# A change to a kernel

A Trainium2 kernel in raw Bass. Each change is traced through the code before it is run; then its result is given, and at the end why.

## The inputs

From the reference program:

~~~python
kernel_name = 'mk_cond_seq_d2_seqx_r2_d6ee20'
~~~

The reference program's inputs, by name, type and shape:

~~~text
x: float32 [4, 1024, 512]
cond_1024: float32 [4, 512]
mask_BxSxSx11_ik0: int32 [4, 1024, 1024, 11]
L0_cond_W_self: float32 [512, 1024]
L0_cond_b_self: float32 [512]
L0_cond_w_bias: float32 [11]
L0_cond_b_bias: float32 []
L0_cond_Wq: float32 [2, 512, 512]
L0_cond_bq: float32 [2, 512]
L0_cond_Wk: float32 [2, 512, 512]
L0_cond_bk: float32 [2, 512]
L0_cond_Wout: float32 [2, 16, 32, 512]
L0_cond_bout: float32 [2, 512]
L1_cond_W_mod: float32 [512, 3072]
L1_cond_b_mod: float32 [3072]
L1_cond_W_qkv: float32 [512, 3072]
L1_cond_W_out: float32 [1024, 512]
L1_cond_b_out: float32 [512]
L1_cond_W1: float32 [512, 2048]
L1_cond_b1: float32 [2048]
L1_cond_W2: float32 [2048, 512]
L1_cond_b2: float32 [512]
~~~

## The kernel

This version passes the check below. Parts that the changes do not touch are left out, as marked.

~~~python
import numpy as np
import concourse.bass as bass
from concourse import mybir
from collections import namedtuple
from contextlib import ExitStack
F32, F32R, I32 = mybir.dt.float32, mybir.dt.float32r, mybir.dt.int32
ACT = mybir.ActivationFunctionType
ALU = mybir.AluOpType
AX = mybir.AxisListType
P = 128
B, S, F = 4, 1024, 512
KC = F // P
BT = S // P
GT = 512 // P
# ... lines 15 to 23 left out
PAIRS = H1 // 2
MLP = 2048
EPS = 1e-5
def ring(ctx, nc, name, n, shape, dt):
    return [ctx.enter_context(nc.sbuf_tensor(f"{name}{i}", shape, dt)) for i in range(n)]
def over_raw(ctx, nc, name, shape, top=False):
    if top:
        raw = ctx.enter_context(nc.sbuf_tensor(name + "_raw", shape, F32, side="right"))
        return raw, nc.alloc_sbuf_tensor_at(name + "_rest", shape, F32R, offset=nc.sbuf_top)
    raw = ctx.enter_context(nc.sbuf_tensor(name + "_raw", shape, F32))
# ... lines 34 to 57 left out
def high(o, first, last=None):
    return o.high[:, first:last or first + 1]
def rest(o, first, last=None):
    return taken(o.rest_a, o.rest_b, first, last or first + 1)
def raw(o, first, last=None):
# ... lines 63 to 77 left out
def sems(ctx, nc, prefix, names):
    handles = [nc.alloc_semaphore(prefix + "_" + n) for n in names.split()]
    def clear():
        numbers = sorted(h.num for h in handles)
        for low in [n for n in numbers if n - 1 not in numbers]:
            high = low
            while high in numbers:
                high += 1
            nc.gpsimd.sem_clear(range(low, high))
        for h in handles:
            nc.release_semaphore(h)
    ctx.callback(clear)
    return handles
# ... lines 91 to 108 left out
def table_rows(queue, b, c4, bd, cg, pn, tab_in):
    for part in range(2):
        for r, row in enumerate((b, B)):
            dst = c4[2 * part + r:2 * part + r + 1, :].bitcast(F32)
# ... lines 113 to 123 left out
def graph_tables(nc, block, chain, first, place, t, ident, mod_t, gates, gp, cg, pn):
    GC = B * 4 * M0
    NT = 4
# ... lines 127 to 138 left out
    with ExitStack() as ctx:
# ... lines 140 to 433 left out
        def _(dve):
# ... lines 435 to 473 left out
            for d in range(2):
                dve.wait_ge(cg_done, d + 1)
                dst = cgs[:].rearrange("r (b h d m) -> r h d b m", b=B, h=H0 // NT, d=2)
# ... lines 477 to 481 left out
            for n in range(8 * KC):
# ... lines 483 to 486 left out
                dst = slice(4 * (j % 4), 4 * (j % 4) + 4)
# ... lines 488 to 539 left out
def graph_attention(nc, block, chain, first, tables_end, t, ident, mod_t, gp, cg, pn, y, w, x_first, norm, y1, w2):
# ... lines 541 to 553 left out
    with ExitStack() as ctx:
# ... lines 555 to 565 left out
        st, mv, ve, half, rstd = norm
# ... lines 567 to 583 left out
        wqk_in, w2_in, w_scaled, w_sums, w_high, w_rest = sems(chain, nc, "graph", "wqk_in w2_in w_scaled w_sums w_high w_rest")
        (rows_in, half_set, stats_done, aggr_done, var_ready, rstd_ready, z_done, zt_done, xm_done, xb_sums, xb_high, xb_rest, y1_in) = sems(
            chain, nc, "graph", "rows_in half_set stats_done aggr_done var_ready rstd_ready z_done zt_done xm_done xb_sums xb_high xb_rest y1_in")
        y_out = sems(chain, nc, "graph", " ".join("y_out%d" % i for i in range(2)))
# ... lines 588 to 606 left out
        def _(sp):
            def store(k):
                sp.wait_ge(y_done, k + 1)
                sp.dma_start(y[k * P:(k + 1) * P, :], yo[k % 2][:]).then_inc(y_out[k % 2], 16)
# ... lines 611 to 666 left out
        def _(act):
# ... lines 668 to 694 left out
            def modulate(n):
                act.wait_ge(zt_done, n + 1)
                for c in range(KC):
                    dst = raw(x_first, (0, 3, 1, 2)[c // 2 * 2 + n // 2])[:, 0, c % 2, n % 2 * P:(n % 2 + 1) * P]
# ... lines 699 to 820 left out
        def _(dve):
# ... lines 822 to 833 left out
            def x_rest(k):
# ... lines 835 to 927 left out
def norm_statistics(dve, rows, stats, mean_var, var_eps, sem, base, var_ready, loaded=()):
# ... lines 929 to 940 left out
def projections(nc, block, chain, t, ident, mod_t, y, q_t, k_t, v_n, xs, pair0, place, base_operands, norm, graph):
    NG = B * S // 512
    NQ = NG * PAIRS // 2
    NV = NG * 2
# ... lines 945 to 948 left out
    st, mv, ve, half, rstd = norm
    with ExitStack() as ctx:
# ... lines 951 to 954 left out
        x_first, w_first, w2_raw, y1 = base_operands
# ... lines 956 to 977 left out
        p_a, p_b, p_d, p_e = pm
        PRODUCTS = ((0, 0, p_a, True), (5, 5, p_b, True), (4, 3, p_d, True), (6, 4, p_e, True),
                    (1, 1, p_a, False), (2, 2, p_d, False), (3, 6, p_e, False))
        m_done, copies, sums, stats_done, var_ready, rstd_ready, w3_in, wv_in, xs_out, pair_in, pair_rounded = sems(
# ... lines 982 to 984 left out
        out_done = [sems(chain, nc, "proj", " ".join("out%d%d" % (u, n) for n in range(4))) for u in range(2)]
        z_done, t_done, xm_done = graph.z_done, graph.zt_done, graph.xm_done
        w_sums, w_high, w_rest = graph.w_sums, graph.w_high, graph.w_rest
        x_sums, x_high, x_rest = graph.xb_sums, graph.xb_high, graph.xb_rest
# ... lines 989 to 995 left out
        def _(sp):
# ... lines 997 to 1018 left out
            def store(v, quad):
                src = slots[v % 2][quad]
                ab, half_ = quad // 2, quad % 2
                if v < NQ:
                    g, p = divmod(v, PAIRS // 2)
                    b, col = g // 2, g % 2 * 512 + half_ * 256
                    dst = (q_t, k_t)[ab][b * PAIRS + 2 * p:b * PAIRS + 2 * p + 2, :, col:col + 256].rearrange("a p n -> p a n")
                    src = src[:].rearrange("p (a n) -> p a n", n=256)
                else:
                    g, s = V_TILES[(v - NQ) // 2], (v - NQ) % 2
                    b, row = g // 2, g % 2 * 512 + half_ * 256 + s * P
                    dst = v_n[b * PAIRS + 4 * ab:b * PAIRS + 4 * ab + 4, row:row + P, :].rearrange("a p d -> p a d")
                    src = src[:].rearrange("p (a d) -> p a d", d=P)
                sp.dma_start(dst, src).then_inc(out_done[v % 2][quad], 16)
# ... lines 1033 to 1068 left out
        def _(act):
            def modulate(g, n):
                r = g * GT + n
                act.wait_ge(t_done, r + 1)
                for c in range(KC):
                    dst = raw(x[g % 2], (0, 3, 1, 2)[c // 2 * 2 + n // 2])[:, 0, c % 2, n % 2 * P:(n % 2 + 1) * P]
# ... lines 1075 to 1077 left out
            def high_w(p, m):
                act.wait_ge(w_sums, 4 * p + 4)
                act.copy(flat(w[p].high[:, GROUPS[m][0]:GROUPS[m][1]]), flat(raw(w[p], *GROUPS[m]))).then_inc(w_high, 1)
            def high_x(g, m):
                act.wait_ge(x_sums, 4 * g + 4)
                act.copy(flat(x[g % 2].high[:, GROUPS[m][0]:GROUPS[m][1]]), flat(raw(x[g % 2], *GROUPS[m]))).then_inc(x_high, 1)
# ... lines 1084 to 1200 left out
        def _(dve):
            def stats(g, n):
                if n == 0:
                    dve.wait_ge(y_in[(g + 1) % 2], 16 * (1 + (g - 1) // 2))
                dve.bn_stats(st[:, n, :], yt[g % 2][:, n, :]).then_inc(stats_done, 1)
# ... lines 1206 to 1214 left out
            def normed(g, n):
                r = g * GT + n
                if n == 0:
                    dve.wait_ge(rstd_ready, g)
                if n >= 2:
                    dve.wait_ge(t_done, r - 1)
                dve.tensor_scalar(z[n % 2][:], yt[g % 2][:, n, :], mv[:, n, 0:1], rstd[:, n:n + 1],
                                  ALU.subtract, ALU.mult).then_inc(z_done, 1)
            def rest_w(p, m):
                dve.wait_ge(w_high, 4 * p + m + 1)
                dve.tensor_tensor(flat(rest(w[p], *GROUPS[m])), flat(raw(w[p], *GROUPS[m])), flat(high(w[p], *GROUPS[m])),
                                  ALU.subtract).then_inc(w_rest, 1)
            def rest_x(g, m):
                o = x[g % 2]
                dve.wait_ge(x_high, 4 * g + m + 1)
                dve.tensor_tensor(flat(rest(o, *GROUPS[m])), flat(raw(o, *GROUPS[m])), flat(high(o, *GROUPS[m])),
                                  ALU.subtract).then_inc(x_rest, 1)
# ... lines 1232 to 1235 left out
            def w_sum(p, n):
                block_sum(dve, w[p], SUMS_W, n, w_sums, 4 * p)
            def x_sum(g, n):
                if n == 0:
                    dve.wait_ge(xm_done, GT * (g + 1))
                block_sum(dve, x[g % 2], SUMS_X, n, x_sums, 4 * g)
# ... lines 1242 to 1254 left out
            def beside(v, step):
                g, p = divmod(v, PAIRS // 2)
                at_ = (p, step)
# ... lines 1258 to 1353 left out
def attention(nc, block, chain, t, ident, q_t, k_t, v_n, pair0, inv, o_t, wo, wo_raw, o_first, o_first_raw, last_ot, last_rb):
    STEPS = 2 * (S // P)
    QB = 4
    NP = B * PAIRS
# ... lines 1358 to 1363 left out
    def more(i, k):
        return k < TS or not (isinstance(i, int) and i == LAST)
    with ExitStack() as ctx:
# ... lines 1367 to 1395 left out
        def _(sp):
# ... lines 1397 to 1418 left out
            def store(p, u):
                spread(p, u)
                sp.wait_ge(o_scaled, p + 1)
                sp.dma_start(o_t[bass.ds(p, 1), :, :].rearrange("a d n -> d (a n)"), ot[u][:]).then_inc(o_stored, 16)
                sp.wait_ge(o_stored, 16 * p + 16)
                sp.sem_inc(o_free, 1)
# ... lines 1425 to 1493 left out
        def _(act):
# ... lines 1495 to 1500 left out
            def empty(i, k):
                dst, src = moved(0, i, k, act)
# ... lines 1503 to 1575 left out
        def _(dve):
# ... lines 1577 to 1593 left out
            def empty(i, k):
                dst, src = moved(1, i, k, dve)
                dve.tensor_copy(dst, src).then_inc(t_out[1], 1)
            def pair_step(i, k):
                for j in (k, k + 1):
                    if more(i, j + 2):
# ... lines 1600 to 1607 left out
            dve.sem_inc(t_out[1], 2)
            dve.memset(ri[:], 0.0).then_inc(ri_clear, 1)
            dve.wait_ge(ri_clear, 1)
            maximum(0, 0)
            maximum(1, 1)
            for k in range(0, TS, 2):
# ... lines 1614 to 1620 stand in the diff
    NG = 2 * B
    NP = B * PAIRS
    BLOCKS = 4 * NP
    STEPS = 16 * NP
    RB = 7
# ... lines 1626 to 1628 left out
    with ExitStack() as ctx:
# ... lines 1630 to 1638 left out
        bias = ring(ctx, nc, "c_bias", 2, [P, F], F32)
        z = over(nc, "c_z", x_first.place, 0, [P, GT, F], F32)
        y1 = over(nc, "d_y1", base, 86016, [P, GT, F], F32)
        st, mv, ve, half, rstd = norm
        po = banks(ctx, nc, "c_po", RB)
# ... lines 1644 to 1651 stand in the diff
        @block.sync
        def _(sp):
            def load_o(g):
                b, hf = g // 2, g % 2
                sp.dma_start(ot[:], o_t[b * PAIRS:(b + 1) * PAIRS, :, hf * 512:(hf + 1) * 512].rearrange("c p n -> p c n")
# ... lines 1657 to 1672 left out
            sp.wait_ge(att.o_scaled, NP)
            sp.dma_start(o_t[NP - 1], last_ot[:]).then_inc(att.o_stored, 16)
            for g in range(NG):
# ... lines 1676 to 1694 left out
                else:
# ... lines 1696 to 1702 left out
                    for n in range(GT):
                        if n == GT - 1:
                            sp.wait_ge(m_done, NG * GT)
                            sp.wait_ge(w1_in, 64)
                            load_w(sp, t, w[2], 2, w1_in, "w1")
                        sp.wait_ge(y_done, g * GT + n + 1)
                        sp.dma_start(y2[(g * GT + n) * P:(g * GT + n + 1) * P, :], yt[hf][:, n, :]).then_inc(y_out[hf], 16)
                    sp.wait_ge(w1_in, 96)
                    load_w(sp, t, w[3], 3, w1_in, "w1")
        @block.gpsimd
        def _(pool):
            pool.memset(half[:], -0.5).then_inc(half_set, 1)
            for g in range(NG):
# ... lines 1716 to 1721 left out
                for n in range(GT):
                    pool.tensor_tensor(yt[hf][:, n, :], yt[hf][:, n, :], bias[u][:], ALU.add).then_inc(y_bias, 1)
                if g == STATS_AT:
                    pool.wait_ge(half_set, 1)
                    pool.wait_ge(var_ready, 1)
                    pool.tensor_tensor(rstd[:], ve[:], half[:], ALU.pow).then_inc(rstd_ready, 1)
# ... lines 1728 to 1733 stand in the diff
            act.wait_ge(att.o_out, BLOCKS + 2)
            act.dma_start(b1[:], t["b1"].rearrange("(k p) -> p k", p=P), allow_slow_non_contiguous=True).then_inc(b_in, 16)
            def round_o(g):
                act.wait_ge(o_in, 16 * g)
                if g >= 2:
                    act.wait_ge(m_done, (g - 1) * GT)
                for c in range(KO):
                    act.copy(oh[g % 2][:, c, :], ot[:, c, :]).then_inc(rounded, 1)
            def modulate(n):
                act.wait_ge(zt_done, n + 1)
                for c in range(KC):
                    dst = raw(x_first, (0, 3, 1, 2)[c // 2 * 2 + n // 2])[:, 0, c % 2, n % 2 * P:(n % 2 + 1) * P]
                    i = act.activation(dst, pt[:, c * P:(c + 1) * P], ACT.Identity,
                                       bias=mod_t[:, 0, 3 * KC + c:3 * KC + c + 1], scale=mod_t[:, 0, 4 * KC + c:4 * KC + c + 1])
                i.then_inc(xm_done, 1)
            for g in range(NG):
                if g + 1 < NG:
                    round_o(g + 1)
                if g in (3, NG - 1):
                    p = g // 4
                    act.wait_ge(w_sums, 4 * p + 4)
# ... lines 1755 to 1791 left out
        def _(dve):
# ... lines 1793 to 1796 left out
            def rest_w(p, m):
                dve.wait_ge(w_high, 4 * p + m + 1)
                dve.tensor_tensor(flat(rest(w[p], *GROUPS[m])), flat(raw(w[p], *GROUPS[m])), flat(high(w[p], *GROUPS[m])),
                                  ALU.subtract).then_inc(w_rest, 1)
            def beside(r):
                if r in (11, 28):
                    p = r // 28
                    dve.wait_ge(w1_in, 32 * p + 32)
                    for n in range(4):
                        block_sum(dve, w[p], SUMS_W, n, w_sums, 4 * p)
                if r == 18:
                    dve.wait_ge(xm_done, GT)
                    for n in range(4):
                        block_sum(dve, x_first, SUMS_X, n, x_sums, 0)
                if r in (20, 21):
                    rest_w(0, 2 * (r - 20))
                    rest_w(0, 2 * (r - 20) + 1)
                if r in (25, 26):
                    for m in (2 * (r - 25), 2 * (r - 25) + 1):
# ... lines 1816 to 1821 stand in the diff
            for g in range(NG):
                hf, u = g % 2, g // 2 % 2
                if g + 1 < NG:
                    split(g + 1)
                if g == STATS_AT:
                    dve.wait_ge(y_done, GT)
                    norm_statistics(dve, yt[0], st, mv, ve, stats_done, 0, var_ready)
                if hf == 0:
                    dve.wait_ge(g_in[u], 32 * (g // 4) + 32)
                for n in range(GT):
                    r = g * GT + n
                    dve.wait_ge(m_done, r + 1)
                    if r >= 2:
                        dve.wait_ge(y_done, r - 1)
                    dve.tensor_tensor(gated[n % 2][:], po[r % RB][:], gate[u][:], ALU.mult).then_inc(gated_done, 1)
                    if r == Z_AT:
                        dve.wait_ge(rstd_ready, 1)
                        for k in range(GT):
# ... lines 1840 to 1846 stand in the diff
    NV = NG * NP
    NB = NV * 7
    ORDER = (0, 5, 4, 6, 1, 2, 3)
    RING, LEAD = 14, 7
    st, mv, ve, half, rstd = norm
    with ExitStack() as ctx:
# ... lines 1853 to 1857 left out
        y1 = prev.y1
        places = [at("blocks%d" % u, 57344 + 14336 * u, [P, 7, 512]) for u in range(2)]
        yt = [y1, at("y_second", 57344, [P, GT, F])]
        kept, total, second, third = [at(name, 65536 + 2048 * n, [P, 512]) for n, name in enumerate(("kept", "total", "second", "third"))]
        gated = [at("gated%d" % n, 73728 + 2048 * n, [P, 512]) for n in range(2)]
        gate = [at("gate%d" % n, 77824 + 2048 * n, [P, F]) for n in range(2)]
        bias = [at("bias%d" % n, 81920 + 2048 * n, [P, F]) for n in range(2)]
        pt = banks(ctx, nc, "d_pt", 2)
# ... lines 1866 to 1875 stand in the diff
        r_in = sems(chain, nc, "mlp", "r_in0 r_in1 r_in2 r_in3")
        y_in = sems(chain, nc, "mlp", "y_in0 y_in1")
        g_in = sems(chain, nc, "mlp", "g_in0 g_in1")
        y_out = sems(chain, nc, "mlp", "y_out0 y_out1")
        z_done, t_done, xm_done = prev.z_done, prev.zt_done, prev.xm_done
        w_sums, w_high, w_rest = prev.w_sums, prev.w_high, prev.w_rest
        x_sums, x_high, x_rest = prev.x_sums, prev.x_high, prev.x_rest
        w1_in, y1_in = prev.w1_in, prev.y1_in
        def free(engine, v, kind):
            if v >= 2:
                engine.wait_ge(out_done[v % 2][kind], 32 * (v // 2))
        def ring_place(n):
            return x[n % RING // 7], n % 7
        def block_of(n):
# ... lines 1890 to 1903 stand in the diff
                    sp.wait_ge(w2_in, 64 * p)
                rows = t["w2"].rearrange("(k p) f -> p k f", p=P)
                for i, (k, c) in enumerate(((0, 0), (1, 0), (1, 1), (0, 1))):
                    k0 = k * MLP // P // 2 + 2 * p
                    sp.dma_start(raw(w[p], i)[:, 0], rows[:, k0:k0 + 2, c * 256:(c + 1) * 256]).then_inc(w2_in, 16)
            def load_block(n):
                v, i = block_of(n)
                if n % 28 == 0:
                    for u in range(2):
                        for kind in range(2):
                            sp.wait_ge(out_done[u][kind], 32 * 2 * (n // 28 + 1))
                if n >= RING:
                    sp.wait_ge(n_done, n - RING + 1)
                if n >= 4:
                    sp.wait_ge(r_in[n % 4], 16 * (n // 4))
                o, r = ring_place(n)
                sp.dma_start(flat(raw(o, r)), gq[v][:, i, :]).then_inc(r_in[n % 4], 16)
# ... lines 1921 to 1924 left out
            def load_rows(g):
                sp.dma_start(yt[g % 2][:], y2[g * 512:(g + 1) * 512, :].rearrange("(a p) f -> p a f", p=P)).then_inc(y_in[g % 2], 16)
            def store_rows(g):
                sp.wait_ge(y_done, 4 * g + 4)
                sp.dma_start(out[g * 512:(g + 1) * 512, :].rearrange("(a p) f -> p a f", p=P), yt[g % 2][:]).then_inc(y_out[g % 2], 16)
            for n in range(2):
                sp.wait_ge(prev.y_out[n], 16 * (B - n) + 16 * GT * n)
            for v in range(NV):
                g, p = divmod(v, NP)
                if p == 2 and g + 2 < NG:
                    sp.wait_ge(z_done, GT * (g + 2))
# ... lines 1936 to 1950 stand in the diff
                    for u in range(2):
                        for kind in range(2):
                            sp.wait_ge(out_done[u][kind], 32 * NV // 2)
                    load_gate(0)
                    load_rows(1)
                    load_gate(1)
                g, k = divmod(n, 28)
                if k == 27 and g >= 1:
                    store_rows(g - 1)
                    if g + 1 < NG:
                        sp.wait_ge(y_out[(g - 1) % 2], 16 * ((g - 1) // 2 + 1))
                        load_rows(g + 1)
                        if g % 2 == 0 and g // 2 + 1 < B:
                            load_gate(g // 2 + 1)
            g = NG - 1
            for hf in range(2):
                sp.wait_ge(y_done, 4 * g + 3 + hf)
                for n in (2 * hf, 2 * hf + 1):
                    sp.dma_start(out[(g * GT + n) * P:(g * GT + n + 1) * P, :], yt[g % 2][:, n, :]).then_inc(y_out[g % 2], 16)
            sp.wait_ge(y_out[0], 16 * B)
            sp.wait_ge(y_out[1], 16 * (B - 1) + 64)
        @block.gpsimd
        def _(pool):
            def rstds(g):
                pool.wait_ge(var_ready, g)
# ... lines 1976 to 1982 stand in the diff
                    if n == 0:
                        pool.wait_ge(gelu_done, 4 * v + 3)
                    else:
                        pool.wait_ge(s_sums, 4 * v + n)
                    if n == 2:
                        pool.wait_ge(gelu_done, 4 * v + 4)
                    pool.tensor_tensor(u[:, o, :], u[:, a, :], u[:, b, :], op).then_inc(s_sums, 1)
            for g in range(NG):
# ... lines 1991 to 1996 left out
                for n in range(GT):
                    pool.tensor_tensor(yt[g % 2][:, n, :], yt[g % 2][:, n, :], bias[u][:], ALU.add).then_inc(y_bias, 1)
                pool.wait_ge(y_bias, GT * g + GT)
                for m, (hf, c) in enumerate(((1, 1), (0, 0), (0, 1), (1, 0))):
                    part = yt[g % 2][:, 2 * hf:2 * hf + 2, c * 256:(c + 1) * 256]
                    pool.wait_ge(gated_done, 4 * g + m + 1)
                    pool.tensor_tensor(part, part, gated[m % 2][:].rearrange("p (a f) -> p a f", f=256), ALU.add).then_inc(y_done, 1)
        @block.scalar
        def _(act):
            def modulate(g, n):
                r = g * GT + n
                act.wait_ge(t_done, r + 1)
                for c in range(KC):
                    dst = raw(x[g % 2], (0, 3, 1, 2)[c // 2 * 2 + n // 2])[:, 0, c % 2, n % 2 * P:(n % 2 + 1) * P]
# ... lines 2011 to 2013 left out
            def high_w(p, m):
                act.wait_ge(w_sums, 4 * p + 4)
                o = w[p % NP]
                act.copy(flat(high(o, *GROUPS[m])), flat(raw(o, *GROUPS[m]))).then_inc(w_high, 1)
            def high_x(g, m):
                act.wait_ge(x_sums, 4 * g + 4)
                act.copy(flat(high(x[g % 2], *GROUPS[m])), flat(raw(x[g % 2], *GROUPS[m]))).then_inc(x_high, 1)
# ... lines 2021 to 2024 left out
            def gelu(v, place, src):
                j = 2 * (v % NP) + (MLP // P // 2 if place in (1, 3) else 0)
                for i in range(2):
                    cols = slice(i * 256, (i + 1) * 256)
                    a = act.activation(places[v % 2][:, place, cols], src[:, cols], ACT.Gelu, bias=b1[:, j + i:j + i + 1])
                a.then_inc(gelu_done, 1)
            act.wait_ge(prev.b_in, 16)
            for v in range(NV):
                g, p = divmod(v, NP)
                u = places[v % 2]
                more = g + 1 < NG
# ... lines 2036 to 2041 stand in the diff
                if v == NV - 1:
                    for n in range(LEAD):
                        high_r(n)
                act.wait_ge(m_done, 7 * v + 5)
                free(act, v, 0)
                gelu(v, 0, p_a)
                act.wait_ge(sums, 5 * v + 3)
                gelu(v, 3, u[:, 3, :])
                if v == 0:
                    act.wait_ge(prev.y_done, B * BT)
                    for m in range(4):
                        high_w(2, m)
                if v == 1:
                    for n in range(2):
                        act.wait_ge(prev.y_out[n], 16 * (B - n) + 16 * GT * n)
                    for m in range(4):
                        high_w(3, m)
                if more and p == 1:
# ... lines 2060 to 2078 stand in the diff
                if k == 21:
                    act.wait_ge(n_done, 28 * g + 22)
                    if g:
                        act.wait_ge(d_sums, 7 * g)
                    else:
                        for u in range(2):
                            for kind in range(2):
                                act.wait_ge(out_done[u][kind], 32 * NV // 2)
                    act.copy(kept[:], acc[0][:]).then_inc(d_copies, 1)
        @block.tensor
        def _(pe):
            def transposes(g, n):
                r = g * GT + n
                pe.wait_ge(z_done, r + 1)
                if n >= 2:
                    pe.wait_ge(xm_done, r - 1)
# ... lines 2095 to 2097 left out
            def hidden(g, p, wi, xi, out_, start):
# ... lines 2099 to 2105 left out
                mm.then_inc(m_done, 1)
            def back(n, i, p):
                o, r = ring_place(n)
                wi = PRODUCTS[i][1]
                for s in range(2):
# ... lines 2111 to 2113 left out
                    for m, (a, b_) in enumerate(terms):
                        mm = pe.matmul(acc[i][:, s * 256:(s + 1) * 256], a, b_, start=(p == 0 and s == 0 and m == 0),
                                       stop=(p == NP - 1 and m == 5), skip_group_check=True)
                mm.then_inc(n_done, 1)
            def bank_free(v, step):
                if step == 0 and v:
                    pe.wait_ge(gelu_done, 4 * v - 3)
# ... lines 2121 to 2133 stand in the diff
            pe.wait_ge(xm_done, GT)
            for v in range(NV):
                g, p = divmod(v, NP)
                if p == 0:
                    pe.wait_ge(x_rest, 4 * g + 4)
                if g == 0:
                    pe.wait_ge(w_rest, 4 * p + 4)
                for step, (wi, xi, out_, start) in enumerate(PRODUCTS):
                    bank_free(v, step)
                    hidden(g, p, wi, xi, out_, start)
                    if v == 1 and step == 0:
                        pe.wait_ge(prev.gated_done, B * BT)
                    if g + 1 < NG and p == 1 and step in (1, 5):
                        transposes(g + 1, step // 5 * 2)
                        transposes(g + 1, step // 5 * 2 + 1)
            for n in range(NB):
                v, i = divmod(n, 7)
                g, p = divmod(v, NP)
                if g == 0:
                    pe.wait_ge(w_rest, 4 * (NP + p) + 4)
                if n == 4:
                    pe.wait_ge(gelu_done, 4 * NV)
                if g and p == 0:
                    if i == 0:
                        pe.wait_ge(d_copies, g)
                    pe.wait_ge(d_sums, 7 * (g - 1) + (0, 1, 2, 4, 5, 6, 7)[i])
                pe.wait_ge(r_rest, n + 1)
                back(n, i, p)
        @block.vector
        def _(dve):
            def stats(g, n):
                if n == 0:
                    dve.wait_ge(y1_in, 16 * g)
                dve.bn_stats(st[:, n, :], y1[:, n, :]).then_inc(stats_done, 1)
            def variance(g):
                dve.wait_ge(stats_done, 5 * (g - 1) + 4)
                for n in range(GT):
                    i = dve.bn_aggr(mv[:, n, :], st[:, n, :])
                i.then_inc(stats_done, 1)
                dve.wait_ge(stats_done, 5 * (g - 1) + 5)
                if g > 1:
                    dve.wait_ge(rstd_ready, g - 1)
                dve.tensor_scalar(ve[:], mv[:, :, 1], EPS, None, ALU.add).then_inc(var_ready, 1)
            def normed(g, n):
                r = g * GT + n
                if n == 0:
                    dve.wait_ge(rstd_ready, g)
                if n >= 2:
                    dve.wait_ge(t_done, r - 1)
                dve.tensor_scalar(z[g % 2][n % 2][:], y1[:, n, :], mv[:, n, 0:1], rstd[:, n:n + 1],
                                  ALU.subtract, ALU.mult).then_inc(z_done, 1)
            def rest_w(p, m):
                o = w[p % NP]
                dve.wait_ge(w_high, 4 * p + m + 1)
                dve.tensor_tensor(flat(rest(o, *GROUPS[m])), flat(raw(o, *GROUPS[m])), flat(high(o, *GROUPS[m])),
                                  ALU.subtract).then_inc(w_rest, 1)
            def rest_x(g, m):
                o = x[g % 2]
                dve.wait_ge(x_high, 4 * g + m + 1)
                dve.tensor_tensor(flat(rest(o, *GROUPS[m])), flat(raw(o, *GROUPS[m])), flat(high(o, *GROUPS[m])),
                                  ALU.subtract).then_inc(x_rest, 1)
# ... lines 2195 to 2198 left out
            def w_sum(p, n):
                block_sum(dve, w[p % NP], SUMS_W if p < NP else SUMS_X, n, w_sums, 4 * p)
            def w2_sums(p):
                dve.wait_ge(w2_in, 64 * (p + 1))
                for n in range(4):
                    w_sum(NP + p, n)
            def x_sum(g, n):
                if n == 0:
                    dve.wait_ge(xm_done, GT * (g + 1))
                block_sum(dve, x[g % 2], SUMS_X, n, x_sums, 4 * g)
            def beside(v, step):
# ... lines 2210 to 2261 stand in the diff
            for v in range(NV):
                u = places[v % 2]
                dve.wait_ge(m_done, 7 * v + 2)
                dve.wait_ge(copies, v + 1)
                free(dve, v, 1)
                dve.tensor_tensor(u[:, 5, :], p_b[:], u[:, 4, :], ALU.add).then_inc(sums, 1)
                beside(v, 0)
                dve.wait_ge(m_done, 7 * v + 3)
                dve.wait_ge(sums, 5 * v + 1)
                dve.tensor_tensor(u[:, 6, :], p_d[:], u[:, 5, :], ALU.add).then_inc(sums, 1)
                beside(v, 1)
                dve.wait_ge(m_done, 7 * v + 4)
                dve.wait_ge(sums, 5 * v + 2)
                free(dve, v, 0)
# ... lines 2276 to 2282 stand in the diff
                beside(v, 4)
            def drained(g, i):
                if i == 0:
                    return
                dve.wait_ge(n_done, 28 * g + 21 + i + 1)
                s = 7 * g
                if i == 1:
                    if g == 0:
                        for u in range(2):
                            for kind in range(2):
                                dve.wait_ge(out_done[u][kind], 32 * NV // 2)
# ... lines 2294 to 2296 left out
                    dve.tensor_tensor(total[:], acc[1][:], kept[:], ALU.add).then_inc(d_sums, 1)
                if i == 2:
                    dve.wait_ge(d_sums, s + 1)
                    dve.tensor_tensor(second[:], acc[2][:], total[:], ALU.add).then_inc(d_sums, 1)
                if i == 3:
                    dve.wait_ge(d_sums, s + 2)
                    dve.tensor_tensor(third[:], acc[3][:], total[:], ALU.add).then_inc(d_sums, 1)
# ... lines 2304 to 2306 left out
                if m >= 2 or g:
                    dve.wait_ge(y_done, 4 * g + m - 1)
# ... lines 2309 to 2314 left out
                dve.tensor_tensor(gated[m % 2][:], acc[i][:], other[:], ALU.add).then_inc(d_sums, 1)
                dve.wait_ge(d_sums, s + 4 + m)
                b = g // 2 % 2
                c = (1, 0, 1, 0)[m]
                part = gated[m % 2][:].rearrange("p (a f) -> p a f", f=256)
                dve.tensor_tensor(part, part, gate[b][:, c * 256:(c + 1) * 256].unsqueeze(1).to_broadcast([P, 2, 256]),
                                  ALU.mult).then_inc(gated_done, 1)
# ... lines 2322 to 2333 stand in the diff
def program(nc, t, out):
    def scratch(name, shape, dt=F32):
        return nc.dram_tensor(name, shape, dt, kind="Internal").ap()
    gates = scratch("gates", (B, 2 * F))
    gp = scratch("graph_gp", (2, B, P, KC, A0))
# ... lines 2339 to 2348 left out
    gq = scratch("hidden_blocks", (2 * B * MLP // P // 4, P, 7, 512))
    with ExitStack() as ctx:
        ident = ctx.enter_context(nc.sbuf_tensor("ident", [P, P], F32))
        mod_t = ctx.enter_context(nc.sbuf_tensor("mod_t", [P, B, 6 * KC], F32))
        chain = ExitStack()
# ... lines 2354 to 2356 left out
        first = first_tile(nc, chain, place)
# ... lines 2358 to 2362 left out
        with chain, nc.Block(no_gpsimd_drain=True) as block:
            tables_end = graph_tables(nc, block, chain, first, place, t, ident, mod_t, gates, gp, cg, pn)
            with ExitStack() as part:
                w_first = [operands(part, nc, "w_qk%d" % p, 256) for p in range(2)]
                part.enter_context(nc.sbuf_tensor("x_first", [P, 11, KC // 2, 256], F32))
# ... lines 2368 to 2373 left out
                y1 = over(nc, "y1", place, 0, [P, GT, F], F32)
# ... lines 2375 to 2395 left out
        with ExitStack() as chain, nc.Block(no_gpsimd_drain=True) as block:
# ... lines 2397 to 2456 left out
~~~

## The check

Each version is built for the chip and then run in the instruction-level simulator with its race detector on. The run must end, and the outputs must be finite and agree with the reference within bounds. A version can fail by a data race, a semaphore race, a deadlock, NaN or inf, wrong values, a read of memory that it has not written, or a refusal by the build. The simulator fills memory that was never written with NaN and refuses most reads of bytes that still belong to an earlier tile.

## Change 1, to the kernel above

~~~diff
--- before.py
+++ after.py
@@ -1614,7 +1614,7 @@
                 pair_step(0, k)
             output(LAST, TS // QB - 1)
     return AttentionEnd(o_out, t_out, next_split, o_scaled, o_stored)
-OutputEnd = namedtuple("OutputEnd", "gated_done y_done y_out b_in z_done zt_done xm_done w_sums w_high w_rest x_sums x_high x_rest w1_in y1 y1_in")
+OutputEnd = namedtuple("OutputEnd", "gated_done y_done y_out b_in z_done zt_done xm_done w_sums w_high w_rest x_sums x_high x_rest w1_in y1 y1_in stats_done var_ready rstd_ready")
 def output_projection(nc, block, chain, t, ident, mod_t, gates, o_t, y, y2, wo, o_first, last_ot, w2_place, base, w, x_first,
                       norm, b1, att):
     KO = INNER // P
@@ -1644,8 +1644,8 @@
         pt, = banks(ctx, nc, "c_pt", 1)
         (rounded, o_split, o_in, m_done, gated_done, bias_done, y_bias, y_done, w1_in, y1_in, b_in, w_sums, w_high, w_rest) = sems(
             chain, nc, "outproj", "rounded o_split o_in m_done gated_done bias_done y_bias y_done w1_in y1_in b_in w_sums w_high w_rest")
-        half_set, stats_done, var_ready, rstd_ready, z_done, zt_done, xm_done, x_sums, x_high, x_rest = sems(
-            chain, nc, "outproj", "half_set stats_done var_ready rstd_ready z_done zt_done xm_done x_sums x_high x_rest")
+        half_set, stats_done, var_ready, rstd_ready, z_done, zt_done, xm_done, x_sums, x_high, x_rest, next_stats, next_var, next_rstd = sems(
+            chain, nc, "outproj", "half_set stats_done var_ready rstd_ready z_done zt_done xm_done x_sums x_high x_rest next_stats next_var next_rstd")
         y_in = sems(chain, nc, "outproj", "y_in0 y_in1")
         g_in = sems(chain, nc, "outproj", "g_in0 g_in1")
         y_out = sems(chain, nc, "outproj", "y_out0 y_out1")
@@ -1728,6 +1728,9 @@
                 for n in range(GT):
                     pool.wait_ge(y_bias, g * GT + n + 1)
                     pool.wait_ge(gated_done, g * GT + n + 1)
+                    if g == NG - 1 and n == GT - 1:
+                        pool.wait_ge(next_var, 1)
+                        pool.tensor_tensor(rstd[:], ve[:], half[:], ALU.pow).then_inc(next_rstd, 1)
                     pool.tensor_tensor(yt[hf][:, n, :], yt[hf][:, n, :], gated[n % 2][:], ALU.add).then_inc(y_done, 1)
         @block.scalar
         def _(act):
@@ -1816,6 +1819,16 @@
                         dve.wait_ge(x_high, m + 1)
                         dve.tensor_tensor(flat(rest(x_first, *GROUPS[m])), flat(raw(x_first, *GROUPS[m])), flat(high(x_first, *GROUPS[m])),
                                           ALU.subtract).then_inc(x_rest, 1)
+                if r == 29:
+                    dve.wait_ge(y1_in, 16)
+                    for n in range(GT):
+                        dve.bn_stats(st[:, n, :], y1[:, n, :]).then_inc(next_stats, 1)
+                    dve.wait_ge(next_stats, GT)
+                    for n in range(GT):
+                        i = dve.bn_aggr(mv[:, n, :], st[:, n, :])
+                    i.then_inc(next_stats, 1)
+                    dve.wait_ge(next_stats, GT + 1)
+                    dve.tensor_scalar(ve[:], mv[:, :, 1], EPS, None, ALU.add).then_inc(next_var, 1)
                 if r in (30, 31):
                     rest_w(1, 2 * (r - 30))
                     rest_w(1, 2 * (r - 30) + 1)
@@ -1840,7 +1853,8 @@
                             dve.tensor_scalar(z[:, k, :], yt[0][:, k, :], mv[:, k, 0:1], rstd[:, k:k + 1],
                                               ALU.subtract, ALU.mult).then_inc(z_done, 1)
                     beside(r)
-    return OutputEnd(gated_done, y_done, y_out, b_in, z_done, zt_done, xm_done, w_sums, w_high, w_rest, x_sums, x_high, x_rest, w1_in, y1, y1_in)
+    return OutputEnd(gated_done, y_done, y_out, b_in, z_done, zt_done, xm_done, w_sums, w_high, w_rest, x_sums, x_high, x_rest, w1_in, y1, y1_in,
+                     next_stats, next_var, next_rstd)
 def mlp(nc, block, chain, t, ident, mod_t, gates, y2, out, gq, base, x_first, w, norm, b1, prev):
     NG = B * S // 512
     NP = MLP // P // 4
@@ -1866,10 +1880,11 @@
         spare = banks(ctx, nc, "d_spare", 2)
         p_b, p_a, p_d, p_e = pm = banks(ctx, nc, "d_pm", 4)
         acc = pt + spare + pm
+        p_f = spare[0]
         PRODUCTS = ((0, 0, p_a, True), (5, 5, p_b, True), (4, 3, p_d, True), (6, 4, p_e, True),
-                    (1, 1, p_a, False), (2, 2, p_d, False), (3, 6, p_e, False))
-        m_done, copies, sums, gelu_done, s_sums, stats_done, var_ready, rstd_ready, w2_in = sems(
-            chain, nc, "mlp", "m_done copies sums gelu_done s_sums stats_done var_ready rstd_ready w2_in")
+                    (1, 1, p_a, False), (2, 2, p_f, True), (3, 6, p_e, False))
+        m_done, copies, sums, gelu_done, s_sums, w2_in = sems(chain, nc, "mlp", "m_done copies sums gelu_done s_sums w2_in")
+        stats_done, var_ready, rstd_ready = prev.stats_done, prev.var_ready, prev.rstd_ready
         n_done, r_high, r_rest, d_copies, d_sums, gated_done, bias_done, y_bias, y_done = sems(
             chain, nc, "mlp", "n_done r_high r_rest d_copies d_sums gated_done bias_done y_bias y_done")
         out_done = [sems(chain, nc, "mlp", "blocks%d_kept blocks%d_sums" % (u, u)) for u in range(2)]
@@ -1890,14 +1905,14 @@
             return n // 7, ORDER[n % 7]
         @block.sync
         def _(sp):
-            def store(v):
-                src, dst = places[v % 2], gq[v]
+            def store_kept(v):
                 sp.wait_ge(gelu_done, 4 * v + 4)
                 for first, last in ((0, 2), (3, 4)):
-                    sp.dma_start(dst[:, first:last, :], src[:, first:last, :]).then_inc(out_done[v % 2][0], 16)
+                    sp.dma_start(gq[v][:, first:last, :], places[v % 2][:, first:last, :]).then_inc(out_done[v % 2][0], 16)
+            def store_sums(v):
                 sp.wait_ge(s_sums, 4 * v + 4)
                 for first, last in ((2, 3), (4, 7)):
-                    sp.dma_start(dst[:, first:last, :], src[:, first:last, :]).then_inc(out_done[v % 2][1], 16)
+                    sp.dma_start(gq[v][:, first:last, :], places[v % 2][:, first:last, :]).then_inc(out_done[v % 2][1], 16)
             def load_w2(p):
                 sp.wait_ge(m_done, 7 * (NV - NP + p + 1))
                 if p:
@@ -1936,15 +1951,22 @@
                     sp.dma_start(y1[:], y2[(g + 2) * 512:(g + 3) * 512, :].rearrange("(a p) f -> p a f", p=P)).then_inc(y1_in, 16)
                 if g == NG - 1:
                     load_w2(p)
-                    if p == 0:
-                        sp.wait_ge(z_done, GT * NG)
-                        load_rows(0)
-                        for n in range(LEAD):
-                            load_block(n)
-                    if p == NP - 1:
-                        for n in range(LEAD, RING):
-                            load_block(n)
-                store(v)
+                store_kept(v)
+                store_sums(v)
+                if v == NV - NP:
+                    sp.wait_ge(z_done, GT * NG)
+                    load_rows(0)
+                    for n in range(4):
+                        load_block(n)
+                if v == NV - NP + 1:
+                    for n in range(4, LEAD):
+                        load_block(n)
+                if v == NV - 2:
+                    sp.wait_ge(m_done, 7 * NV)
+                    for n in range(LEAD, LEAD + 4):
+                        load_block(n)
+            for n in range(LEAD + 4, RING):
+                load_block(n)
             for n in range(RING, NB):
                 load_block(n)
                 if n == RING + 6:
@@ -1976,7 +1998,7 @@
                 pool.tensor_tensor(rstd[:], ve[:], half[:], ALU.pow).then_inc(rstd_ready, 1)
             for v in range(NV):
                 g, p = divmod(v, NP)
-                if p == 0 and g + 1 < NG:
+                if p == 0 and 1 <= g < NG - 1:
                     rstds(g + 1)
                 u = places[v % 2]
                 for n, (o, a, b, op) in enumerate(SUMS_W):
@@ -2036,6 +2058,15 @@
                 act.wait_ge(m_done, 7 * v + 1)
                 free(act, v, 1)
                 act.copy(u[:, 4, :], p_a[:]).then_inc(copies, 1)
+                if v:
+                    act.wait_ge(sums, 5 * v)
+                    gelu(v - 1, 1, places[(v - 1) % 2][:, 1, :])
+                if more and p == 3:
+                    high_x(g + 1, 2)
+                    high_x(g + 1, 3)
+                if v == NV - 2:
+                    for m in range(4):
+                        high_w(NP, m)
                 if more and p == 1:
                     modulate(g + 1, 0)
                     modulate(g + 1, 1)
@@ -2060,19 +2091,18 @@
                     modulate(g + 1, 2)
                     modulate(g + 1, 3)
                 if more and p == 2:
-                    for m in range(4):
-                        high_x(g + 1, m)
-                if not more and p in (1, 2):
-                    for m in range(4):
-                        high_w(NP + p - 1, m)
+                    high_x(g + 1, 0)
+                    high_x(g + 1, 1)
                 act.wait_ge(sums, 5 * v + 4)
                 gelu(v, 2, u[:, 2, :])
-                act.wait_ge(sums, 5 * v + 5)
-                gelu(v, 1, u[:, 1, :])
+            act.wait_ge(sums, 5 * NV)
+            gelu(NV - 1, 1, places[(NV - 1) % 2][:, 1, :])
+            for m in range(4):
+                high_w(NP + 1, m)
             for n in range(LEAD, NB + LEAD):
                 if n < NB:
                     high_r(n)
-                if n in (LEAD + 3, LEAD + 11):
+                if n in (LEAD + 5, LEAD + 13):
                     for m in range(4):
                         high_w(NP + 2 + (n - LEAD) // 8, m)
                 g, k = divmod(n - LEAD + 1, 28)
@@ -2121,13 +2151,13 @@
                 if step == 1 and v:
                     pe.wait_ge(sums, 5 * v - 4)
                 if step == 2 and v:
-                    pe.wait_ge(sums, 5 * v - 1)
+                    pe.wait_ge(sums, 5 * v - 3)
                 if step == 3 and v:
                     pe.wait_ge(sums, 5 * v)
                 if step == 4:
                     pe.wait_ge(copies, v + 1)
-                if step == 5:
-                    pe.wait_ge(sums, 5 * v + 2)
+                if step == 5 and v:
+                    pe.wait_ge(sums, 5 * v - 1)
                 if step == 6:
                     pe.wait_ge(sums, 5 * v + 3)
             pe.wait_ge(prev.gated_done, B * BT - 4)
@@ -2210,52 +2240,56 @@
                 g, p = divmod(v, NP)
                 at_ = (p, step)
                 if g == 0:
-                    if at_ in ((0, 1), (0, 2)):
-                        if step == 1:
+                    if at_ == (0, 0):
+                        normed(1, 0)
+                        normed(1, 1)
+                    if at_ in ((0, 2), (0, 3)):
+                        if step == 2:
                             dve.wait_ge(w1_in, 96)
-                        w_sum(2, 2 * step - 2)
-                        w_sum(2, 2 * step - 1)
-                    if at_ in ((0, 3), (0, 4)):
-                        rest_w(2, 2 * step - 6)
-                        rest_w(2, 2 * step - 5)
-                    if at_ in ((1, 0), (1, 1)):
-                        if step == 0:
+                        w_sum(2, 2 * step - 4)
+                        w_sum(2, 2 * step - 3)
+                    if at_ in ((1, 0), (1, 2)):
+                        rest_w(2, step)
+                        rest_w(2, step + 1)
+                    if at_ in ((1, 3), (1, 4)):
+                        if step == 3:
                             dve.wait_ge(w1_in, 128)
-                        w_sum(3, 2 * step)
-                        w_sum(3, 2 * step + 1)
-                    if at_ in ((1, 3), (1, 4)):
-                        rest_w(3, 2 * step - 6)
-                        rest_w(3, 2 * step - 5)
-                if g + 1 < NG:
-                    if at_ in ((0, 0), (0, 1)):
-                        stats(g + 1, 2 * step)
-                        stats(g + 1, 2 * step + 1)
+                        w_sum(3, 2 * step - 6)
+                        w_sum(3, 2 * step - 5)
+                    if at_ in ((2, 0), (2, 4)):
+                        rest_w(3, step // 2)
+                        rest_w(3, step // 2 + 1)
+                elif g + 1 < NG:
                     if at_ == (0, 2):
+                        for n in range(GT):
+                            stats(g + 1, n)
+                    if at_ == (0, 3):
                         variance(g + 1)
                     if at_ == (0, 4):
                         normed(g + 1, 0)
                         normed(g + 1, 1)
+                if g + 1 < NG:
                     if at_ == (1, 2):
                         normed(g + 1, 2)
                         normed(g + 1, 3)
-                    if at_ in ((2, 1), (2, 2)):
-                        x_sum(g + 1, 2 * step - 2)
-                        x_sum(g + 1, 2 * step - 1)
-                    if p == 3 and step < 3:
-                        rest_x(g + 1, step)
-                        if step == 2:
-                            rest_x(g + 1, 3)
+                    if at_ in ((2, 2), (2, 3)):
+                        x_sum(g + 1, 2 * step - 4)
+                        x_sum(g + 1, 2 * step - 3)
+                    if at_ == (2, 4):
+                        rest_x(g + 1, 0)
+                    if at_ == (3, 0):
+                        rest_x(g + 1, 1)
+                    if at_ == (3, 2):
+                        rest_x(g + 1, 2)
+                        rest_x(g + 1, 3)
                 else:
                     if at_ == (1, 2):
                         w2_sums(0)
-                    if at_ in ((2, 0), (2, 1)):
-                        rest_w(NP, 2 * step)
-                        rest_w(NP, 2 * step + 1)
-                    if at_ == (2, 2):
+                    if at_ in ((2, 2), (2, 3)):
+                        rest_w(NP, 2 * step - 4)
+                        rest_w(NP, 2 * step - 3)
+                    if at_ == (2, 4):
                         w2_sums(1)
-                    if at_ in ((3, 0), (3, 1)):
-                        rest_w(NP + 1, 2 * step)
-                        rest_w(NP + 1, 2 * step + 1)
                     if p == 3 and step >= 2:
                         for n in (range(3), range(3, 5), range(5, LEAD))[step - 2]:
                             rest_r(n)
@@ -2276,7 +2310,7 @@
                 dve.tensor_tensor(u[:, 3, :], p_e[:], u[:, 6, :], ALU.add).then_inc(sums, 1)
                 beside(v, 2)
                 dve.wait_ge(m_done, 7 * v + 6)
-                dve.tensor_tensor(u[:, 2, :], p_d[:], u[:, 5, :], ALU.add).then_inc(sums, 1)
+                dve.tensor_tensor(u[:, 2, :], p_f[:], u[:, 6, :], ALU.add).then_inc(sums, 1)
                 beside(v, 3)
                 dve.wait_ge(m_done, 7 * v + 7)
                 dve.tensor_tensor(u[:, 1, :], p_e[:], u[:, 5, :], ALU.add).then_inc(sums, 1)
@@ -2322,12 +2356,15 @@
             for n in range(LEAD, NB + LEAD):
                 if n < NB:
                     rest_r(n)
-                if n in (LEAD + 1, LEAD + 9):
+                if n in (LEAD, LEAD + 1):
+                    for m in range(2):
+                        rest_w(NP + 1, 2 * (n - LEAD) + m)
+                if n in (LEAD + 3, LEAD + 11):
                     w2_sums(2 + (n - LEAD) // 8)
-                if n in (LEAD + 4, LEAD + 5, LEAD + 12, LEAD + 13):
+                if n in (LEAD + 6, LEAD + 7, LEAD + 14, LEAD + 15):
                     k = (n - LEAD) // 8
                     for m in range(2):
-                        rest_w(NP + 2 + k, 2 * ((n - LEAD) % 8 - 4) + m)
+                        rest_w(NP + 2 + k, 2 * ((n - LEAD) % 8 - 6) + m)
                 g, k = divmod(n - LEAD + 1, 28)
                 if k >= 21:
                     drained(g, k - 21)
~~~

### Trace

1. The hunks, in order.
- OutputEnd gains stats_done, var_ready and rstd_ready; output_projection allocates next_stats, next_var and next_rstd.
- Pool: before the last `y_done` add, it waits on `next_var` and writes `rstd`.
- DVE, r == 29: bn_stats, bn_aggr and ve on `y1`, through st, mv and ve.
- mlp: `p_f = spare[0]`; step 5 becomes `(2, 2, p_f, True)`; three semaphores now come from prev.
- SP: store is split, and the block loads move.
- Pool: rstds only for `1 <= g < NG - 1`.
- ACT: gelu of place 1 moves into trip v+1; high_x and high_w move.
- PE: bank_free step 2 waits 5v-3; step 5 waits 5v-1 and only `if ... v`.
- DVE: beside is rescheduled; u[:, 2] reads p_f and u[:, 6]; the w2 sums and rests move.

2. Early statistics. Does the pool block DVE? Pool waits on next_var only before its 32nd y_done. DVE reaches r=29 needing y_done 28, and later needs 29 and 30, all given before that add. No cycle. DVE's `wait_ge(y1_in, 16)` depends on a y1 load whose SP line is left out.

3. Counts of the carried semaphores. next_stats ends at 4+1 = 5. In mlp, `variance(2)` waits 5*1+4 = 9 and then 10, which its own five increments supply. next_var and next_rstd are 1; normed(1, n) waits rstd_ready 1; pool's rstds(2) at g=1 waits var_ready 2; variance(2) waits rstd_ready 1. The last is g+1 = 7 at g=6. These agree.

4. Arithmetic of p_f. Before, p_d held steps 2 and 5 and u[:, 5] was added. Now u[:, 6] = p_d + u[:, 5], and u[:, 2] = p_f + u[:, 6], which is the same sum. u[:, 6] is complete because DVE waited for `sums` 5v+2 before writing u[:, 3]. With its own bank and start True, the group no longer adds to p_d. Step 2 may therefore reuse p_d after sums 5(v-1)+2 = 5v-3, and p_f after 5(v-1)+4 = 5v-1. Both match for v >= 1.

5. p_f at v = 0: who used that bank before? mlp allocates `pt` 2, `spare` 2 and `pm` 4, all eight banks. output_projection allocates `po = banks(ctx, nc, "c_po", RB)` with RB = 7 and then one `pt`, also all eight. The body of banks is left out; taken in allocation order, po[0..6] are banks 0 to 6 and c_pt is bank 7, while d_pt is 0 and 1, d_spare 2 and 3, d_pm 4 to 7.
The code's waits agree with this. PE enters mlp after `pe.wait_ge(prev.gated_done, B * BT - 4)`, that is 28, which leaves r = 28, 29, 30, 31 in po[0], po[1], po[2], po[3] unread. Banks 4 to 7, those of pm, are free. The full count, `pe.wait_ge(prev.gated_done, B * BT)`, comes only `if v == 1 and step == 0`, before the first transposes into pt.

6. So spare[0] is po[2], whose last reader is DVE's `gated[n % 2][:], po[r % RB][:]` at r = 30. PE now writes it at v = 0, step 5. Is some other wait enough? PE's waits up to there are: gated_done 28; xm_done 4 (made after r = Z_AT, before r = 18); x_rest 4 (r = 26); w_rest 4 (r = 21); bank_free step 4, `copies` 1; and step 5, now nothing as v is 0.
The copies increment is ACT's `act.copy(u[:, 4, :], p_a[:])`, which waits m_done 1. Earlier on ACT, the last group waits `w_sums` 4p+4 = 8, made by DVE's beside(28), so ACT is behind the read of r = 28 at most by the printed lines; lines 1755 to 1791 hold the rest of that stream and are not guessed at.

7. The removed wait is what mattered: step 5 formerly had `pe.wait_ge(sums, 5 * v + 2)` at every v, and `sums` comes from mlp's DVE code, which follows r = 31 on the in-order VectorE queue. At v = 0 it would have ordered p_f after r = 30. Step 6's `sums` 5v+3 still does, but one step too late.

8. Can PE really get there first? DVE has stats, aggr, the y1_in wait and rest_w between r = 29 and 31, and r = 30 also waits y_done 29 from Pool. PE runs steps 0 to 5 with only ACT's copy between. No semaphore decides the order. The Trainium skill's PSUM page says that a TensorE write against a VectorE read of one bank and quadrant collides and is not arbitrated by hardware. If PE comes first, r = 30's product is also overwritten.

9. The deferred gelu. ACT at v+1 waits sums 5(v+1), then runs gelu(v, 1); gelu_done still counts places 0, 3, 2, 1. PE step 0 at v needs 4v-3, the first gelu of v-1. SP's store_kept(v) needs 4v+4, reached in ACT's trip v+1, whose free(act, v+1, 1) wants the stores of v-1 only. That closes without a cycle.

10. x and w schedules. x_sum at (2,2) and (2,3) precedes high_x 0 and 1 at p = 2; rest_x follows at (2,4) and (3,0); high_x 2 and 3 at p = 3 precede (3,2). PE wants x_rest only at the next g. w2_sums(0) at v=29 precedes high_w(NP) at v=30, and rest_w(NP) comes at (2,2) and (2,3). rest_w(2) at (1,0) and (1,2) precedes PE v=2; rest_w(3) at (2,0) and (2,4) precedes v=3. These close.

11. Block loads. Blocks 0 to 6 go to x[0], idle after g = 6 and loaded after load_w2(0)'s m_done 7*29. Blocks 7 to 13 go to x[1] after `m_done, 7 * NV`. Block 4 comes after the r_in wait. The z buffers' address for the earlier normed(1, 0) is left out.

12. Weighing: counts and arithmetic hold. The exposed place is PE's first p_f matmul at v = 0 against DVE's gating read of po[2] at r = 30; the full gated_done wait stands one trip later and the old sums wait is gone. The forecast is an unordered PSUM access, resting on in-order bank allocation.

Verdict before the run: it fails with a data race (chance of passing: 14 in 100).

### Result

The version failed with a data race.

~~~text
PsumBankConflict: PSUM bank conflict (core 0): PE WRITE(d_spare0) and the earlier DVE READ(c_po2) both use PSUM bank 2, partitions 0-31, and nothing orders them: the earlier instruction is DVE instruction #2446 and engine PE is only synchronized with DVE instructions through #2435.
Prior Instruction I-35133 : DVE TensorTensor wait:S[outproj_y_done]>=29 out=[dt.float32@c_gated0_set:[[512, 128], [1, 512]]] in=[dt.float32@c_po2_set:[[512, 128], [1, 512]], dt.float32@c_gate1_set:[[512, 128], [1, 512]]] op=AluOpType.mult  update:S[outproj_gated_done]++1
Current Instruction I-37860 :  PE Matmult out=[dt.float32@d_spare0_set:[[512, 128], [1, 256]]] in=[dt.float32r@x_mlp_high_33648_set+1024:[[3584, 128], [1, 256]], dt.float32r@w1_0_rest_0_33654_set+1024:[[2048, 128], [1, 128]]] start_tensor_calc=True stop_tensor_calc=False tile_size=(128, 128) tile_position=(0, 0) 
~~~

## Trying a fix

Steps 5 to 7 found it: I-37860 writes d_spare0 in bank 2, I-35133 reads c_po2 at r = 30, whose increment makes gated_done 31. The same slip recurs at the end: `back(2, 2, 0)` writes `acc[2]`, also `p_f`, while r_rest 3 precedes DVE's last `p_f` read, sums 5 * NV - 1.

~~~diff
--- before.py
+++ after.py
@@ -2157,4 +2157,6 @@
                 if step == 4:
                     pe.wait_ge(copies, v + 1)
+                if step == 5 and not v:
+                    pe.wait_ge(prev.gated_done, B * BT - 1)
                 if step == 5 and v:
                     pe.wait_ge(sums, 5 * v - 1)
@@ -2182,4 +2184,6 @@
                 if g == 0:
                     pe.wait_ge(w_rest, 4 * (NP + p) + 4)
+                if n == 2:
+                    pe.wait_ge(sums, 5 * NV - 1)
                 if n == 4:
                     pe.wait_ge(gelu_done, 4 * NV)
~~~

Count 31 covers the read of `po[2]`; count 159 covers the last `p_f` read before `acc[2]` is written. Neither wait closes a cycle: r = 30 needs only earlier y_done counts and printed side work, and count 159 needs m_done 7 * 31 + 6, already given. The remaining risk is the earlier `normed(1, 0)`: its z buffers stand in left-out lines, and may overlap bytes that the last output-projection work still uses. Chance of passing: 75 in 100.

The patched version passed the check.

The run confirms that the patched version passes the simulator's check; it was not run on a chip. Both waits cure real gaps; the one at n == 2 was not tested alone. The patch gives up PE's step 5 running beside the read at r = 30. The forecast's "needs only earlier y_done counts and printed side work" is too narrow: r = 30 also waits for `m_done` 31, which earlier PE work gives, and r = 29 has `dve.wait_ge(y1_in, 16)`, whose load is left out.

## Why change 1 failed

The rule is that two engines' accesses to one PSUM bank and the same partitions need an order. The Trainium skill's PSUM page says that the hardware does not arbitrate a TensorE write against a VectorE read there, so overlap on a chip raises an error and corrupts reads. Before the change, `p_d` was free at entry, and `back` at n = 2 wrote a spare bank that mlp did not read before.

The trace in hindsight. The forecast was right. Steps 5 to 7 decided it and hold. Step 5 took the bank numbers from an assumed allocation order, since the body of `banks` is left out; the message confirms it for the pair that matters, `c_po2` and `d_spare0` in bank 2. Step 6 left ACT's unseen lines open; the message settles that nothing reaching PE orders the read at r = 30. The trace missed the second exposure of the bank: `rest_r(2)` is issued in `beside(v, 2)`, before the last `p_f` read, so `r_rest` 3 does not cover that read. The patched version has a wait for it; no run shows this pair failing.

To carry over. When an accumulator moves to a spare PSUM bank, find that bank's last accesses in the preceding stage and its first accesses in the following one, and check that a wait, direct or through other engines, orders each pair on different engines, the first trip included where a guard such as `and v` drops it.
